# A change to a kernel

A Trainium2 kernel in raw Bass. Each change is traced through the code before it is run; then its result is given, and at the end why.

## The inputs

From the reference program:

~~~python
kernel_name = 'mk_seq_postln_d1_jaxref_r2_9bd3cb'
~~~

The reference program's inputs, by name, type and shape:

~~~text
L0_attn_x: float32 [4, 2048, 512]
L0_attn_band_importance: float32 [1, 1024]
L0_attn_Wq: float32 [512, 512]
L0_attn_bq: float32 [512]
L0_attn_Wk: float32 [512, 512]
L0_attn_bk: float32 [512]
L0_attn_Wv: float32 [512, 512]
L0_attn_bv: float32 [512]
L0_attn_Wo: float32 [512, 512]
L0_attn_bo: float32 [512]
L0_attn_gamma: float32 [512]
L0_attn_beta: float32 [512]
L0_ffn_weight: float32 [512, 512]
~~~

## The kernel

This version passes the check below. Parts that the changes do not touch are left out, as marked.

~~~python
from contextlib import ExitStack
import numpy as np
import concourse.bass as bass
from concourse import mybir
ALU = mybir.AluOpType
ACT = mybir.ActivationFunctionType
AX = mybir.AxisListType
F32 = mybir.dt.float32
F32R = mybir.dt.float32r
BF16 = mybir.dt.bfloat16
P = 128
NB, L, D = 4, 2048, 512
NH, HD = 16, 32
LBAND = 1024
TOPK = 3
HG = 4
NG = NH // HG
NS = NB * NG
IC = D // P
QB = 512
NQB = L // QB
NKC = L // P
UNITS = HG * (QB // P) * NQB
SCALE = 1.0 / float(np.sqrt(HD))
LN_EPS = 1e-5
MASKED = -2.0 ** 80
# ... lines 27 to 50 stand in the diff
def pair_steps(eng, step):
    step(0, 0, True, False)
    step(1, 1, True, True)
    with eng.Fori(0, (NPAIR - 2) // 2) as i:
        for par in range(2):
# ... lines 56 to 62 stand in the diff
            return ctx.enter_context(nc.sbuf_tensor(name, shape, dt))
# ... lines 64 to 74 stand in the diff
        wq = sb("wq", [P, IC, P])
        bias = sb("bias", [P, 3 * NG])
        hi = sb("hi", [P, 2, QB], F32R)
        lo = sb("lo", [P, 2, QB], F32R)
        umax = sb("umax", [P, UNITS // NQB, NQB])
        negm = sb("negm", [P, HG * NQB])
        msplit = sb("msplit", [P, 2 * HG * NQB])
        mhi = sb("mhi", [P, HG * NQB], F32R)
        mrow = sb("mrow", [2 * HG * NQB, P], F32R)
        ident = sb("ident", [P, P])
        identb = sb("identb", [P, P], BF16)
        ones = sb("ones", [P, P])
        hadm = sb("hadm", [P, P])
        ternT = sb("ternT", [P, IC, D], BF16)
        wscale = sb("wscale", [P, D])
        small = sb("small", [P, 64])
        band_buf = vst[0:1].rearrange("p a c d -> p (a c d)")[:, 0:2 * (LBAND + 8)].rearrange("p (a n) -> p a n", a=2)
        stats = sb("stats", [P, 2 * TPG, 6])
        mv = sb("mv", [P, 2 * TPG, 2])
        lnv = sb("lnv", [P, 2 * TPG, 4])
        qsc = sb("qsc", [P, TPG, 4])
        rows = prob[:].rearrange("p a b c -> p (a b) c")
# ... lines 97 to 99 left out
        tR = [[rows[:, 8 + 2 * i + t, :] for t in range(2)] for i in range(2)]
        tC = [hi[:, t, :].bitcast(F32) for t in range(2)]
# ... lines 102 to 115 stand in the diff
        band_row = rows[0:1, 8:10, :].rearrange("p a n -> p (a n)")
        band_all = band_buf[0:1, 0, :]
# ... lines 118 to 124 stand in the diff
        had_ld = sem("had_ld")
        bias_ld = sem("bias_ld")
        mask_ld = sem("mask_ld")
        wkv_ld = sem("wkv_ld")
# ... lines 129 to 135 stand in the diff
        c_st = sem("c_st")
        stk_ones = sem("stk_ones")
# ... lines 138 to 144 left out
        tern_c = sem("tern_c")
        kproj = sem("kproj")
        vproj = sem("vproj")
        qproj = sem("qproj")
        k_hi = sem("k_hi")
        k_lo = sem("k_lo")
        v_cp = sem("v_cp")
        q_hi = sem("q_hi")
        q_lo = sem("q_lo")
        msc = sem("msc")
        mred = sem("mred")
# ... lines 156 to 158 left out
        mcp = sem("mcp")
        sc = sem("sc")
        ex = sem("ex")
# ... lines 162 to 168 stand in the diff
        c_xb = sem("c_xb")
        c_xg = sem("c_xg")
# ... lines 171 to 187 left out
        k_stk = [sem("k_stk0"), sem("k_stk1")]
        xk_ld = [sem("xk_ld0"), sem("xk_ld1")]
        c_ldc = [sem(f"c_ldc{t}") for t in range(TPG)]
        c_ldx = [sem(f"c_ldx{t}") for t in range(TPG)]
# ... lines 192 to 249 stand in the diff
                        .then_inc(c_ldc[t], 16)
                def load_rows(k, t):
                    sp.dma_start(tX[t], x[bass.ds(b * L + k * (TPG * P) + t * P, P), :]).then_inc(c_ldx[t], 16)
# ... lines 253 to 260 left out
                def store(k, par, former=True):
                    if former:
                        sp.wait_ge(c_st, (b * NPAIR + k) * (TPG * 16))
                    for t in range(TPG):
                        sp.wait_ge(c_o, (b * NPAIR + k) * TPG + t + 1)
                        sp.dma_start(out[bass.ds(b * L + k * (TPG * P) + t * P, P), :], tA[par][t]).then_inc(c_st, 16)
# ... lines 267 to 280 left out
                wait_alone(sp, c_st, (b + 1) * (NPAIR * TPG * 16), passed)
            sp.dma_start(rows[0:1, 8:10, :], band.rearrange("a (b n) -> a b n", b=2)).then_inc(band_ld, 16)
            sp.dma_start(rows[:, 0:4, :], w_ffn.rearrange("(c p) n -> p c n", p=P)).then_inc(wf_ld, 16)
            load_w(wkv[:, 0], 1, 0).then_inc(wkv_ld, 16)
            load_w(wkv[:, 1], 2, 0).then_inc(wkv_ld, 16)
            load_w(wq[:], 0, 0).then_inc(wq_ld, 16)
            sp.dma_start(bias[:], bqkv).then_inc(bias_ld, 16)
            load_x(xk[:, 0], 0, 0).then_inc(xk_ld[0], 16)
            load_x(xk[:, 1], 0, 1).then_inc(xk_ld[1], 16)
            load_x(xq[:], 0, 0).then_inc(xq_ld, 16)
            sp.dma_start(hadm[:], had).then_inc(had_ld, 16)
            sp.sem_inc(cst, 16)
            sp.wait_ge(stk_ones, 4)
# ... lines 294 to 423 stand in the diff
                    def output_projection(t):
                        pe.wait_ge(c_ldc[t], (g + 1) * 16)
                        if tail:
                            pe.wait_ge(c_n1, g * TPG)
                        for h in range(NG):
                            mm = nc.tensor.matmul(ps_wo[t], tC[t][:, h * P:(h + 1) * P], wo_sb[:, h, :],
                                                  start=h == 0, stop=h == NG - 1)
                        mm.then_inc(c_wo, 1)
                    if head:
                        output_projection(0)
                    if tail:
                        for t in range(TPG):
                            pe.wait_ge(c_w, (g - 1) * TPG + t + 1)
                            for c in range(IC):
                                mm = nc.tensor.transpose(ps_t[t][:, c * P:(c + 1) * P], w[t][:, c * P:(c + 1) * P], ident[:])
                            mm.then_inc(c_wt, 1)
                            pe.wait_ge(c_wtc, (g - 1) * TPG + t + 1)
                            for c in range(IC):
                                mm = nc.tensor.matmul(ps_h[t][:, c * P:(c + 1) * P], a[t][:, c * P:(c + 1) * P], hadm[:],
                                                      start=True, stop=True)
                            mm.then_inc(c_h, 1)
                    if head:
                        output_projection(1)
                    if tail:
                        for t in range(TPG):
                            pe.wait_ge(c_q, (g - 1) * TPG + t + 1)
                            for c in range(IC):
                                mm = nc.tensor.transpose(ps_t[t].bitcast(BF16)[:, c * P:(c + 1) * P],
                                                         a[t].bitcast(BF16)[:, c * P:(c + 1) * P], identb[:])
                            mm.then_inc(c_qt, 1)
                        for t in range(TPG):
                            pe.wait_ge(c_qtc, (g - 1) * TPG + t + 1)
                            for c in range(IC):
                                mm = nc.tensor.matmul(ps_h[t], w[t].bitcast(BF16)[:, c * P:(c + 1) * P], ternT[:, c, :],
                                                      start=c == 0, stop=c == IC - 1)
                            mm.then_inc(c_ffn, 1)
                pair_steps(pe, step)
            pe.wait_ge(idf, 5)
# ... lines 462 to 531 stand in the diff
                    a, w = tA[1 - par], tW[1 - par]
                    former = (g - 1) * TPG
# ... lines 534 to 537 left out
                    if tail:
                        for t in range(TPG):
                            if not head:
                                act.wait_ge(c_st, (former - TPG) * 16)
                            act.wait_ge(c_wt, former + t + 1)
                            nc.scalar.activation(a[t], ps_t[t], ACT.Copy).then_inc(c_wtc, 1)
                        for t in range(TPG):
                            act.wait_ge(c_q1, former + t + 1)
                            act.wait_ge(c_h, former + t + 1)
                            nc.scalar.activation(a[t].bitcast(BF16)[:, 0:D], w[t], ACT.Copy, bias=-MAGIC).then_inc(c_q, 1)
                    if head:
                        roots(chain + 1, slice(0, TPG))
                    if tail:
                        for t in range(TPG):
                            act.wait_ge(c_qt, former + t + 1)
                            act.wait_ge(c_q, former + t + 1)
                            nc.scalar.activation(w[t].bitcast(BF16)[:, 0:D], ps_t[t].bitcast(BF16)[:, 0:D],
                                                 ACT.Copy).then_inc(c_qtc, 1)
                    roots(chain + 1 + head, slice(0 if head else TPG, 2 * TPG if tail else TPG))
                pair_steps(act, step)
            act.sem_inc(oz_cp, 1)
# ... lines 559 to 603 stand in the diff
                nc.vector.tensor_copy(mhi[:], negm[:]).then_inc(mstep, 1)
# ... lines 605 to 617 stand in the diff
                    g = b * NPAIR + k
# ... lines 619 to 622 left out
                    steps = [0]
                    def mark(ins):
                        steps[0] += 1
                        ins.then_inc(c_dve, 1)
                        return steps[0]
                    def own(k):
                        dve.wait_ge(c_dve, base + k)
                    def statistics(col, src):
                        k = mark(nc.vector.bn_stats(stats[:, col, :], src))
                        wait_alone(dve, c_dve, base + k, passed)
                        return mark(nc.vector.bn_aggr(mv[:, col, :], stats[:, col, :]))
                    def inverse_roots(last, number, cols):
                        own(last)
                        nc.vector.tensor_scalar(lnv[:, cols, 0], mv[:, cols, 1], LN_EPS, None, ALU.add).then_inc(c_ve, 1)
# ... lines 637 to 652 left out
                    if tail:
# ... lines 654 to 662 left out
                        for t in range(TPG):
                            own(mark(nc.vector.tensor_scalar(w0[t], ps_h[t], qsc[:, t, 2:3], 7.0, ALU.mult, ALU.min)))
                            nc.vector.tensor_scalar(w0[t], w0[t], -8.0, MAGIC, ALU.max, ALU.add).then_inc(c_q1, 1)
# ... lines 666 to 683 left out
                    if head:
                        for t in range(TPG):
                            normal(t, r[t]).then_inc(c_x1, 1)
                        for t in range(TPG):
                            dve.wait_ge(c_x1, g * TPG + t + 1)
                            a, s, half = r[t], tS[t], D // 2
# ... lines 690 to 707 left out
            nc.vector.tensor_reduce(band_s[:, 0:1], band_row, AX.X, ALU.max, negate=True).then_inc(band_mx, 1)
# ... lines 709 to 715 left out
            nc.vector.tensor_scalar(qmask[:, 0:LBAND], band_all2[:, 0:LBAND], FOUND, MASKED, ALU.is_equal, ALU.mult)\
                .then_inc(mask_ok, 1)
            dve.wait_ge(wf_ld, 16)
            step(nc.vector.tensor_reduce(small[:, 0:IC], wf, AX.X, ALU.add, apply_absolute_value=True))
            step(nc.vector.tensor_scalar(small[:, 0:IC], small[:, 0:IC], 1.0 / D, 1e-5, ALU.mult, ALU.max))
            step(nc.vector.tensor_scalar(small[:, 4:4 + IC], small[:, 0:IC], 0.5, None, ALU.mult))
            step(nc.vector.tensor_scalar(small[:, 8:8 + IC], small[:, 0:IC], -0.5, None, ALU.mult))
            dve.wait_ge(idf, 5)
            for oc in range(IC):
                step(nc.vector.tensor_scalar(neg, wf[:, oc], small[:, 8 + oc:9 + oc], None, ALU.is_lt))
                step(nc.vector.scalar_tensor_tensor(out=ternb[:, oc], in0=wf[:, oc], scalar=small[:, 4 + oc:5 + oc], in1=neg,
                                                    op0=ALU.is_gt, op1=ALU.subtract))
                ins = nc.vector.tensor_scalar(diag[:, oc * P:(oc + 1) * P], ident[:], small[:, oc:oc + 1], None, ALU.mult)
                if oc < IC - 1:
                    step(ins)
# ... lines 731 to 766 stand in the diff
                wait_alone(pool, c_par, (b + 1) * 64, passed)
                def add_bias(k, t, par):
                    pool.wait_ge(c_ldx[t], (b * NPAIR + k + 1) * 16)
                    nc.gpsimd.tensor_tensor(tR[par][t], tX[t], bob, ALU.add).then_inc(c_xb, 1)
                def add_beta(k, t):
                    pool.wait_ge(c_xb, (b * NPAIR + k) * TPG + t + 1)
                    nc.gpsimd.tensor_tensor(tS[t], tX[t], bet, ALU.add).then_inc(c_xg, 1)
                def step(k, par, more=True):
                    g = b * NPAIR + k
                    for t in range(TPG):
                        pool.wait_ge(c_n1, g * TPG + t + 1)
                        pool.wait_ge(c_xg, g * TPG + t + 1)
                        nc.gpsimd.tensor_tensor(tR[par][t], tR[par][t], gam, ALU.mult).then_inc(c_ng, 1)
# ... lines 780 to 791 left out
                with pool.Fori(0, (NPAIR - 2) // 2) as i:
# ... lines 793 to 801 left out
            pool.wait_ge(idf, 4)
# ... lines 803 to 821 stand in the diff
           L0_attn_Wo, L0_attn_bo, L0_attn_gamma, L0_attn_beta, L0_ffn_weight):
# ... lines 823 to 825 left out
    x = np.asarray(L0_attn_x).reshape(NB * L, D)
# ... lines 827 to 829 left out
    def interleave(a):
        return a.reshape(-1, NG, HG, HD).transpose(0, 1, 3, 2).reshape(a.shape)
    wq, wk, wv = (np.asarray(w).T for w in (L0_attn_Wq, L0_attn_Wk, L0_attn_Wv))
    bq, bk, bv = (np.asarray(v) for v in (L0_attn_bq, L0_attn_bk, L0_attn_bv))
    arrays = {
        "x": x,
        "xT": x.T,
# ... lines 837 to 852 left out
~~~

## The check

Each version is built for the chip and then run in the instruction-level simulator with its race detector on. The run must end, and the outputs must be finite and agree with the reference within bounds. A version can fail by a data race, a semaphore race, a deadlock, NaN or inf, wrong values, a read of memory that it has not written, or a refusal by the build. The simulator fills memory that was never written with NaN and refuses most reads of bytes that still belong to an earlier tile.

## Change 1, to the kernel above

~~~diff
--- before.py
+++ after.py
@@ -27,24 +27,32 @@
 MAGIC = 1.5 * 2.0 ** 23
 RMASK, RM0, RSTACK, RALL = 96, 97, 97, 99
 PAD, FOUND = -5.0, -7.0
-NPB = 4
+NPB = 6
 NSTK = 3 * 16
-POOL_CHUNKS = [0, 1, 2, 4, 5, 7, 8, 10, 11]
-NADD = len(POOL_CHUNKS) - 1
-ADD_OF = {c: max(i - 1, 0) for i, c in enumerate(POOL_CHUNKS)}
-PE_FIRST = next(c for c in range(NKC) if c not in POOL_CHUNKS)
-FIRST_UNITS = 1
+NBLK = NG * NQB
+NSB, NMB = 3, 3
+PE_SUMS = [2, 5, 8, 11, 14, 15]
+POOL_SUMS = [c for c in range(NKC) if c not in PE_SUMS]
+NADD = len(POOL_SUMS) - 1
+ADD_OF = {c: max(i - 1, 0) for i, c in enumerate(POOL_SUMS)}
+UNIT_CHUNKS = range(1, 14)
 TPG = 2
 NPAIR = L // P // TPG
 CHAINS = 2 * NPAIR + 1
 D_FIRST, D_BOTH, D_LAST = 28, 42, 19
 D_BATCH = D_FIRST + (NPAIR - 1) * D_BOTH + D_LAST
-def unit_steps():
-    places = [(c, i) for c in range(FIRST_UNITS, NKC - 1) for i in ((0, 1, 2, 2) if c in POOL_CHUNKS else (0, 1, 1, 2, 2, 3))]
-    steps = {}
+def unit_places():
+    places = {c: [[], [], [], []] for c in range(NKC)}
     for u in range(UNITS):
-        steps.setdefault(places[u * len(places) // UNITS], []).append(u)
-    return steps
+        c, k = divmod(u * 5 * len(UNIT_CHUNKS) // UNITS, 5)
+        places[UNIT_CHUNKS[c]][min(k, 3)].append(u)
+    return places
+def former_chunk(c):
+    if c >= NPB:
+        return c - NPB, False
+    return max(k for k in range(NKC) if k % NPB == c), True
+def block_of(eng, b, i):
+    return eng.Fori(b * NBLK + i, b * NBLK + i + 1)
 def wait_alone(eng, sem, value, passed):
     eng.wait_ge(sem, value)
     eng.sem_inc(passed, 1)
@@ -56,7 +64,7 @@
             step(i * 2 + (2 + par), par, True, True)
     step(NPAIR, 0, False, True)
 def build(nc, x, xT, wT, bqkv, woT, w_ffn, band, gamma, beta, bo, had, out):
-    units_at = unit_steps()
+    units_at = unit_places()
     ctxT = nc.dram_tensor("ctxT_dram", (NS, P, L), F32, kind="Internal").ap()
     with ExitStack() as ctx:
         def sb(name, shape, dt=F32):
@@ -64,11 +72,12 @@
         def sem(name):
             return ctx.enter_context(nc.semaphore(name))
         kst = [sb(f"kst{i}", [P, HG, L], F32R) for i in range(2)]
-        qcur = sb("qcur", [P, NQB, HG, QB], F32R)
-        qnew = sb("qnew", [P, HG, QB], F32R)
+        qst = [sb(f"qst{i}", [P, HG, QB], F32R) for i in range(2)]
         vst = sb("vst", [P, 2, NKC, P])
         prob = sb("prob", [P, NPB, HG, QB])
         acc = sb("acc", [P, HG, QB])
+        obuf = sb("obuf", [P, QB])
+        zinv = sb("zinv", [P, QB])
         xk = sb("xk", [P, 2, IC, QB])
         xq = sb("xq", [P, IC, QB])
         wkv = sb("wkv", [P, 2, IC, P])
@@ -102,14 +111,14 @@
         tX = [lo[:, t, :].bitcast(F32) for t in range(2)]
         wo_sb = vst[:, 1].rearrange("p c d -> p (c d)").rearrange("p (g n) -> p g n", g=IC)
         gam, bet, bob = acc[:, 0, :], acc[:, 1, :], acc[:, 2, :]
-        ps_s = ctx.enter_context(nc.psum_tensor("ps_s", [P, HG, QB], F32))
+        ps_s = ctx.enter_context(nc.psum_tensor("ps_s", [P, NSB, QB], F32))
         ps_o = ctx.enter_context(nc.psum_tensor("ps_o", [P, QB], F32))
         ps_z = ctx.enter_context(nc.psum_tensor("ps_z", [P, QB], F32))
-        ps_m = ctx.enter_context(nc.psum_tensor("ps_m", [P, 2, QB], F32))
+        ps_m = ctx.enter_context(nc.psum_tensor("ps_m", [P, NMB, QB], F32))
         ps_wo = [ps_s[:, t, :] for t in range(2)]
-        ps_h = [ps_s[:, 2 + t, :] for t in range(2)]
+        ps_h = [ps_s[:, 2, :], ps_m[:, 2, :]]
         ps_t = [ps_o[:, :], ps_z[:, :]]
-        zbuf, obuf = (prob[:, (NKC - 1) % NPB, h, :] for h in (2, 3))
+        ps_tern = [ps_s[:, 0, :], ps_s[:, 1, :], ps_s[:, 2, :], ps_m[:, 2, :]]
         wf = rows[:, 0:4, :]
         ternb = rows[:, 4:6, :].rearrange("p a n -> p (a n)").bitcast(BF16).rearrange("p (c n) -> p c n", c=IC)
         neg, diag = rows[:, 6, :], rows[:, 7, :]
@@ -118,7 +127,7 @@
         band_e, band_e_pad = band_all[:, 0:LBAND], band_all[:, LBAND:]
         band_all2 = band_buf[0:1, 1, :]
         band_s = small[0:1, 16:32]
-        qmask = qnew[0:1].rearrange("p h x -> p (h x)")
+        qmask = qst[0][0:1].rearrange("p h x -> p (h x)")
         passed = sem("passed")
         band_ld = sem("band_ld")
         wf_ld = sem("wf_ld")
@@ -129,7 +138,6 @@
         wq_ld = sem("wq_ld")
         xq_ld = sem("xq_ld")
         q_stk = sem("q_stk")
-        q_copy = sem("q_copy")
         q_cur = sem("q_cur")
         cst = sem("cst")
         c_par = sem("c_par")
@@ -162,7 +170,7 @@
         pv = sem("pv")
         padd = sem("padd")
         zdone = sem("zdone")
-        zinv = sem("zinv")
+        zrec = sem("zrec")
         oz_cp = sem("oz_cp")
         cnorm = sem("cnorm")
         cbias = sem("cbias")
@@ -192,58 +200,56 @@
         block = ctx.enter_context(nc.Block())
         @block.sync
         def _(sp):
-            def load_x(dst, stage, blk):
-                b = (stage >> 2) & (NB - 1)
-                return sp.dma_start(dst, xT.rearrange("(c p) t -> p c t", p=P)[:, :, bass.ds(b * L + blk * QB, QB)])
-            def load_w(dst, which, stage):
-                g = stage & (NG - 1)
-                return sp.dma_start(dst, wT[which].rearrange("(c p) n -> p c n", p=P)[:, :, bass.ds(g * P, P)])
+            def batch_of(b, blk):
+                return b if blk < NBLK or isinstance(b, int) else (b + 1) & (NB - 1)
+            def load_x(dst, batch, blk):
+                return sp.dma_start(dst, xT.rearrange("(c p) t -> p c t", p=P)[:, :, bass.ds(batch * L + blk * QB, QB)])
+            def load_w(dst, which, g):
+                return sp.dma_start(dst, wT[which].rearrange("(c p) n -> p c n", p=P)[:, :, g * P:(g + 1) * P])
             def stack(dst, parts, done):
                 for r, part in enumerate(parts):
                     sp.dma_start(dst[HD * r:HD * r + HD].bitcast(F32), part.bitcast(F32)).then_inc(done, 16)
-            def keys(stage, par):
+            def keys(stage, b, s):
+                par = s % 2
                 for t in range(NQB):
                     wait_alone(sp, vproj, stage * NQB + t + 1, passed)
                     if t < 2:
-                        load_x(xk[:, t], stage, t + 2).then_inc(xk_ld[t], 16)
+                        load_x(xk[:, t], batch_of(b, s * NQB), t + 2).then_inc(xk_ld[t], 16)
                     else:
-                        load_x(xk[:, t - 2], stage + 1, t - 2).then_inc(xk_ld[t - 2], 16)
+                        load_x(xk[:, t - 2], batch_of(b, (s + 1) * NQB), t - 2).then_inc(xk_ld[t - 2], 16)
                     sp.wait_ge(k_hi, stage * NQB + t + 1)
                     sp.wait_ge(k_lo, stage * NQB + t + 1)
                     stack(kst[par][:, :, t * QB:(t + 1) * QB], (hi[:, t % 2], lo[:, t % 2], hi[:, t % 2]),
                           k_stk[t % 2])
-                load_w(wkv[:, 0], 1, stage + 1).then_inc(wkv_ld, 16)
-                load_w(wkv[:, 1], 2, stage + 1).then_inc(wkv_ld, 16)
-            def queries(f):
+                load_w(wkv[:, 0], 1, (s + 1) % NG).then_inc(wkv_ld, 16)
+                load_w(wkv[:, 1], 2, (s + 1) % NG).then_inc(wkv_ld, 16)
+            def queries(f, b, k):
                 sp.wait_ge(q_hi, f + 1)
                 sp.wait_ge(q_lo, f + 1)
-                stack(qnew[:], (hi[:, 0], hi[:, 0], lo[:, 0]), q_stk)
-                load_x(xq[:], (f + 1) >> 2, (f + 1) & 3).then_inc(xq_ld, 16)
-                load_w(wq[:], 0, (f + 1) >> 2).then_inc(wq_ld, 16)
-            def copy(f, j):
-                sp.wait_ge(q_stk, (f + 1) * NSTK)
-                sp.dma_start(qcur[0:RMASK, bass.ds(j, 1)].rearrange("p a h x -> p (a h x)").bitcast(F32),
-                             qnew[0:RMASK].rearrange("p h x -> p (h x)").bitcast(F32)).then_inc(q_copy, 16)
-                wait_alone(sp, q_copy, (f + 1) * 16, passed)
-            def maxima(f, j):
+                stack(qst[k % 2], (hi[:, 0], hi[:, 0], lo[:, 0]), q_stk)
+                load_x(xq[:], batch_of(b, k + 1), (k + 1) % NQB).then_inc(xq_ld, 16)
+                load_w(wq[:], 0, (k + 1) // NQB % NG).then_inc(wq_ld, 16)
+            def maxima(f, k):
                 sp.wait_ge(mcp, f + 1)
                 for r in range(2):
-                    row = qcur[RM0 + r:RM0 + r + 1, bass.ds(j, 1)].rearrange("p a h x -> p (a h x)")
+                    row = qst[k % 2][RM0 + r:RM0 + r + 1].rearrange("p h x -> p (h x)")
                     sp.dma_start(row.bitcast(F32), mrow[HG * NQB * r:HG * NQB * (r + 1), :].bitcast(F32)).then_inc(q_cur, 16)
-            def store_context(n, stage, j):
+            def store_context(n, i, stage):
                 wait_alone(sp, cbias, n + 1, passed)
-                sp.dma_start(ctxT[bass.ds(stage, 1), :, bass.ds(j * QB, QB)].rearrange("s p l -> p (s l)"), obuf)\
+                j = i % NQB
+                sp.dma_start(ctxT[bass.ds(stage, 1), :, j * QB:(j + 1) * QB].rearrange("s p l -> p (s l)"), obuf[:])\
                     .then_inc(cst, 16)
             def tokens(b):
-                wait_alone(sp, pv, (b + 1) * (NG * NQB * NKC), passed)
-                sp.wait_ge(cst, (b + 1) * (NG * NQB * 16) + 16)
+                wait_alone(sp, pv, (b + 1) * (NBLK * NKC) + NKC, passed)
+                sp.wait_ge(zdone, (b + 1) * NBLK + 1)
+                sp.wait_ge(cst, (b + 1) * (NBLK * 16) + 16)
                 sp.dma_start(wo_sb, woT.rearrange("(g p) n -> p g n", p=P)).then_inc(c_par, 16)
                 sp.dma_start(gam, gamma.partition_broadcast(P)).then_inc(c_par, 16)
                 sp.dma_start(bet, beta.partition_broadcast(P)).then_inc(c_par, 16)
                 sp.dma_start(bob, bo.partition_broadcast(P)).then_inc(c_par, 16)
                 for t in range(2):
                     sp.wait_ge(k_stk[t], (b * NG + NG + 1) * (2 * NSTK))
-                sp.wait_ge(q_stk, (b * (NG * NQB) + NG * NQB + NQB + 1) * NSTK)
+                sp.wait_ge(q_stk, (b * NBLK + NBLK + 2) * NSTK)
                 def load_context(k, t):
                     sp.dma_start(tC[t].rearrange("p (g n) -> p g n", g=NG),
                                  ctxT.rearrange("s p l -> p s l")[:, bass.ds(b * NG, NG), bass.ds(k * (TPG * P) + t * P, P)])\
@@ -294,130 +300,118 @@
             sp.wait_ge(mask_ok, 2)
             for par in range(2):
                 for h in range(HG):
-                    sp.dma_start(kst[par][RMASK:RMASK + 1, h].bitcast(F32),
-                                 qnew[0:1].rearrange("p h x -> p (h x)").bitcast(F32)).then_inc(mask_ld, 16)
+                    sp.dma_start(kst[par][RMASK:RMASK + 1, h].bitcast(F32), qmask.bitcast(F32)).then_inc(mask_ld, 16)
             sp.wait_ge(mask_ld, 2 * HG * 16)
-            keys(0, 0)
-            queries(0)
-            with sp.Fori(0, NQB) as j:
-                copy(j, j)
-                queries(j + 1)
-                maxima(j, j)
+            keys(0, 0, 0)
+            queries(0, 0, 0)
+            maxima(0, 0)
+            queries(1, 0, 1)
             with sp.Fori(0, NB) as b:
-                with sp.Fori(0, NG // 2) as half:
-                    for par in range(2):
-                        stage = b * NG + half * 2 + par
-                        keys(stage + 1, 1 - par)
-                        with sp.Fori(0, NQB) as j:
-                            n = stage * NQB + j
-                            wait_alone(sp, sc, (n + 1) * (2 * NKC), passed)
-                            copy(n + NQB, j)
-                            queries(n + (NQB + 1))
-                            maxima(n + NQB, j)
-                            store_context(n, stage, j)
+                for i in range(NBLK):
+                    with block_of(sp, b, i) as n:
+                        s = i // NQB
+                        if i % NQB == 0:
+                            keys((n >> 2) + 1, (n >> 4) & (NB - 1), s + 1)
+                        maxima(n + 1, i + 1)
+                        wait_alone(sp, sc, (n + 1) * (HG * NKC), passed)
+                        queries(n + 2, (n >> 4) & (NB - 1), i + 2)
+                        store_context(n, i, (n >> 2) & (NS - 1))
                 tokens(b)
             sp.wait_ge(c_st, NS * NQB * 16)
             sp.wait_ge(wkv_ld, (NS + 2) * 32)
-            sp.wait_ge(wq_ld, ((NS + 1) * NQB + 2) * 16)
-            sp.wait_ge(xq_ld, ((NS + 1) * NQB + 2) * 16)
-            sp.wait_ge(q_cur, (NS + 1) * NQB * 32)
+            sp.wait_ge(wq_ld, (NS * NQB + 3) * 16)
+            sp.wait_ge(xq_ld, (NS * NQB + 3) * 16)
+            sp.wait_ge(q_cur, (NS * NQB + 1) * 32)
             for t in range(2):
                 sp.wait_ge(xk_ld[t], (NS + 1) * 32 + 16)
         @block.tensor
         def _(pe):
-            def keys(stage, par, first=False):
+            def keys(stage, n=None):
                 pe.wait_ge(wkv_ld, (stage + 1) * 32)
                 for t in range(NQB):
                     pe.wait_ge(xk_ld[t % 2], stage * 32 + (t // 2 + 1) * 16)
                     if t > 0:
                         pe.wait_ge(k_lo, stage * NQB + t)
-                    elif not first:
-                        pe.wait_ge(q_lo, stage * NQB + 1)
+                    elif n is not None:
+                        pe.wait_ge(q_lo, n + 2)
                     for c in range(IC):
                         mm = nc.tensor.matmul(ps_m[:, 0, :], wkv[:, 0, c], xk[:, t % 2, c], start=c == 0, stop=c == IC - 1)
                     mm.then_inc(kproj, 1)
                     if t > 0:
                         pe.wait_ge(v_cp, stage * NQB + t)
-                    elif not first:
-                        pe.wait_ge(mcp, stage * NQB)
+                    elif n is not None:
+                        pe.wait_ge(mcp, n + 1)
                     for u in range(QB // P):
                         for c in range(IC):
                             mm = nc.tensor.matmul(ps_m[:, 1, u * P:(u + 1) * P], xk[:, t % 2, c, u * P:(u + 1) * P],
                                                   wkv[:, 1, c], start=c == 0, stop=c == IC - 1)
                     mm.then_inc(vproj, 1)
-            def queries(f, first=False):
+                pe.wait_ge(k_lo, (stage + 1) * NQB)
+                pe.wait_ge(v_cp, (stage + 1) * NQB)
+            def queries(f):
                 pe.wait_ge(wq_ld, (f + 1) * 16)
                 pe.wait_ge(xq_ld, (f + 1) * 16)
-                if first:
-                    pe.wait_ge(k_lo, NQB)
-                else:
-                    pe.wait_ge(mred, f * UNITS)
                 for c in range(IC):
                     mm = nc.tensor.matmul(ps_m[:, 0, :], wq[:, c], xq[:, c], start=c == 0, stop=c == IC - 1)
                 mm.then_inc(qproj, 1)
-            def unit(u, f, stage, par, first=False):
+            def unit(u, f, k, stage=None):
                 if u == 0:
                     pe.wait_ge(q_stk, (f + 1) * NSTK)
-                    for t in range(2):
-                        pe.wait_ge(k_stk[t], (stage + 1) * (2 * NSTK))
-                    pe.wait_ge(v_cp, (stage + 1) * NQB)
-                elif u == 1 and not first:
-                    pe.wait_ge(mcp, f)
-                elif u >= 2:
-                    pe.wait_ge(mred, f * UNITS + u - 1)
+                    if stage is not None:
+                        for t in range(2):
+                            pe.wait_ge(k_stk[t], (stage + 1) * (2 * NSTK))
+                elif u >= NMB:
+                    pe.wait_ge(mred, f * UNITS + u - NMB + 1)
                 m, kb = divmod(u, NQB)
                 h, qt = divmod(m, QB // P)
-                nc.tensor.matmul(ps_m[:, u % 2, :], qnew[0:RSTACK, h, qt * P:(qt + 1) * P],
-                                 kst[par][0:RSTACK, h, kb * QB:(kb + 1) * QB], start=True, stop=True).then_inc(msc, 1)
+                nc.tensor.matmul(ps_m[:, u % NMB, :], qst[k % 2][0:RSTACK, h, qt * P:(qt + 1) * P],
+                                 kst[k // NQB % 2][0:RSTACK, h, kb * QB:(kb + 1) * QB], start=True, stop=True).then_inc(msc, 1)
             def maxima_to_rows(f, first=False):
                 if not first:
                     pe.wait_ge(q_cur, f * 32)
                 pe.wait_ge(mneg, f + 1)
                 nc.tensor.transpose(ps_m[0:2 * HG * NQB, 1, 0:P], msplit[:], ident[:]).then_inc(mtr, 1)
-            def scores(c, p, par, j):
-                for h in (2 * p, 2 * p + 1):
-                    mm = nc.tensor.matmul(ps_s[:, h, :], kst[par][0:RALL, h, c * P:(c + 1) * P],
-                                          qcur[0:RALL, bass.ds(j, 1), h, :].rearrange("p a x -> p (a x)"),
-                                          start=True, stop=True)
-                mm.then_inc(sc, 1)
+            def score(n, i, c, h, head=False):
+                if c == 0 and h == 0:
+                    pe.wait_ge(q_cur, (n + 1) * 32)
+                if not head or h >= NSB:
+                    pe.wait_ge(ex, n * (HG * NKC) + (HG * c + h - NSB + 1))
+                nc.tensor.matmul(ps_s[:, (i * HG * NKC + HG * c + h) % NSB, :], kst[i // NQB % 2][0:RALL, h, c * P:(c + 1) * P],
+                                 qst[i % 2][0:RALL, h, :], start=True, stop=True).then_inc(sc, 1)
             def column_sums(src, first, last):
                 for h in range(HG):
                     mm = nc.tensor.matmul(ps_z[HD * h:HD * h + HD, :], ones[:, 0:HD], src[:, h, :], start=first, stop=last)
                 return mm
-            def attend(n, f, stage, par, j):
-                pe.wait_ge(q_copy, (n + 1) * 16)
-                pe.wait_ge(q_cur, (n + 1) * 32)
-                scores(0, 0, par, j)
-                scores(0, 1, par, j)
+            def attend(n, i):
                 for c in range(NKC):
-                    if c == NKC - 1:
-                        queries(f + 1)
-                    for p in range(2):
-                        pe.wait_ge(ex, n * (2 * NKC) + 2 * c + p + 1)
+                    for h in range(HG):
                         if c < NKC - 1:
-                            scores(c + 1, p, par, j)
-                        for u in units_at.get((c, p), ()):
-                            unit(u, f, stage + 1, 1 - par)
+                            score(n, i, c + 1, h)
+                        elif i < NBLK - 1:
+                            score(n + 1, i + 1, 0, h)
+                        for u in units_at[c][h]:
+                            unit(u, n + 1, i + 1, (n >> 2) + 1 if i % NQB == NQB - 1 else None)
+                    if c == NKC - 2:
+                        maxima_to_rows(n + 1)
+                        queries(n + 2)
                     if c == 0:
-                        pe.wait_ge(oz_cp, n * 2 + 1)
+                        pe.wait_ge(oz_cp, n + 1)
+                    pe.wait_ge(ex, n * (HG * NKC) + HG * c + HG)
                     for h in range(HG):
-                        mm = nc.tensor.matmul(ps_o[HD * h:HD * h + HD, :], vst[:, par, c, HD * h:HD * h + HD],
+                        mm = nc.tensor.matmul(ps_o[HD * h:HD * h + HD, :], vst[:, i // NQB % 2, c, HD * h:HD * h + HD],
                                               prob[:, c % NPB, h, :], start=c == 0, stop=c == NKC - 1)
-                    if c in POOL_CHUNKS:
-                        mm.then_inc(pv, 1)
-                    for u in units_at.get((c, 2), ()):
-                        unit(u, f, stage + 1, 1 - par)
-                    if c not in POOL_CHUNKS:
-                        column_sums(prob[:, c % NPB], c == PE_FIRST, False).then_inc(pv, 1)
-                    for u in units_at.get((c, 3), ()):
-                        unit(u, f, stage + 1, 1 - par)
-                maxima_to_rows(f)
-                pe.wait_ge(padd, (n + 1) * NADD)
+                    if c in PE_SUMS:
+                        if c == PE_SUMS[0]:
+                            pe.wait_ge(zrec, n + 1)
+                        mm = column_sums(prob[:, c % NPB], c == PE_SUMS[0], False)
+                    mm.then_inc(pv, 1)
+                pe.wait_ge(padd, n * NADD + 2 * NADD)
                 column_sums(acc, False, True).then_inc(zdone, 1)
             def tokens(b):
                 pe.wait_ge(c_par, (b + 1) * 64)
-                pe.wait_ge(oz_cp, (b + 1) * (2 * NG * NQB) + 1)
-                wait_alone(pe, mcp, (b + 1) * (NG * NQB) + NQB, passed)
+                pe.wait_ge(oz_cp, (b + 1) * NBLK + 1)
+                pe.wait_ge(zrec, (b + 1) * NBLK + 1)
+                wait_alone(pe, mcp, (b + 1) * NBLK + 1, passed)
                 def step(k, par, head, tail):
                     g = b * NPAIR + k
                     a, w = tA[1 - par], tW[1 - par]
@@ -462,70 +456,78 @@
             pe.wait_ge(tern_ok, 1)
             for c in range(IC):
                 for oc in range(IC):
-                    nc.tensor.transpose(ps_s[:, c, :].bitcast(BF16)[:, oc * P:(oc + 1) * P],
+                    nc.tensor.transpose(ps_tern[c].bitcast(BF16)[:, oc * P:(oc + 1) * P],
                                         ternb[:, oc, c * P:(c + 1) * P], identb[:])
             for oc in range(IC):
                 mm = nc.tensor.matmul(ps_o[:, oc * P:(oc + 1) * P], ones[:], diag[:, oc * P:(oc + 1) * P], start=True, stop=True)
             mm.then_inc(tern_t, 1)
             pe.wait_ge(mask_ld, 2 * HG * 16)
             pe.wait_ge(tern_c, 5)
-            keys(0, 0, first=True)
-            queries(0, first=True)
-            with pe.Fori(0, NQB) as j:
-                for u in range(UNITS):
-                    unit(u, j, 0, 0, first=True)
-                queries(j + 1)
-                maxima_to_rows(j, first=True)
-                wait_alone(pe, q_cur, (j + 1) * 32, passed)
+            pe.sem_inc(pv, NKC)
+            pe.sem_inc(zdone, 1)
+            keys(0)
+            queries(0)
+            for u in range(UNITS):
+                unit(u, 0, 0, 0)
+            maxima_to_rows(0, first=True)
+            queries(1)
             with pe.Fori(0, NB) as b:
-                with pe.Fori(0, NG // 2) as half:
-                    for par in range(2):
-                        stage = b * NG + half * 2 + par
-                        keys(stage + 1, 1 - par)
-                        with pe.Fori(0, NQB) as j:
-                            n = stage * NQB + j
-                            attend(n, n + NQB, stage, par, j)
+                for i in range(NBLK):
+                    with block_of(pe, b, i) as n:
+                        if i == 0:
+                            for h in range(HG):
+                                score(n, 0, 0, h, head=True)
+                        if i % NQB == 0:
+                            keys((n >> 2) + 1, n)
+                        attend(n, i)
                 tokens(b)
                 wait_alone(pe, c_st, (b + 1) * (NPAIR * TPG * 16), passed)
         @block.scalar
         def _(act):
-            def bias_of(which, stage):
-                return bias[:, bass.ds((stage & (NG - 1)) + which * NG, 1)]
-            def keys(stage, par, first=False):
+            def bias_of(which, s):
+                g = s % NG
+                return bias[:, which * NG + g:which * NG + g + 1]
+            def keys(stage, s, n=None):
                 for t in range(NQB):
-                    if t == 0 and not first:
-                        act.wait_ge(q_stk, (stage * NQB + 1) * NSTK)
+                    if t == 0 and n is not None:
+                        act.wait_ge(q_stk, (n + 2) * NSTK)
                     if t >= 2:
                         act.wait_ge(k_stk[t % 2], stage * (2 * NSTK) + NSTK)
-                    wait_alone(act, kproj, stage * NQB + t + 1, passed)
-                    nc.scalar.activation(hi[:, t % 2], ps_m[:, 0, :], ACT.Identity, bias=bias_of(1, stage)).then_inc(k_hi, 1)
+                    act.wait_ge(kproj, stage * NQB + t + 1)
+                    nc.scalar.activation(hi[:, t % 2], ps_m[:, 0, :], ACT.Identity, bias=bias_of(1, s)).then_inc(k_hi, 1)
                     act.wait_ge(vproj, stage * NQB + t + 1)
-                    nc.scalar.activation(vst[:, par, t * (QB // P):(t + 1) * (QB // P), :].rearrange("p c d -> p (c d)"),
+                    nc.scalar.activation(vst[:, s % 2, t * (QB // P):(t + 1) * (QB // P), :].rearrange("p c d -> p (c d)"),
                                          ps_m[:, 1, :], ACT.Copy).then_inc(v_cp, 1)
-            def queries(f):
-                wait_alone(act, qproj, f + 1, passed)
-                nc.scalar.activation(hi[:, 0], ps_m[:, 0, :], ACT.Identity, bias=bias_of(0, f >> 2)).then_inc(q_hi, 1)
+            def queries(f, k):
+                act.wait_ge(qproj, f + 1)
+                nc.scalar.activation(hi[:, 0], ps_m[:, 0, :], ACT.Identity, bias=bias_of(0, k // NQB)).then_inc(q_hi, 1)
             def maxima_rows(f):
                 act.wait_ge(mtr, f + 1)
                 nc.scalar.activation(mrow[:], ps_m[0:2 * HG * NQB, 1, 0:P], ACT.Copy).then_inc(mcp, 1)
-            def attend(n, f):
-                for c in range(NKC):
-                    for p in range(2):
-                        act.wait_ge(sc, n * (2 * NKC) + 2 * c + p + 1)
-                        if c >= NPB and p == 0:
-                            act.wait_ge(pv, n * NKC + c - NPB + 1)
-                            if c - NPB in POOL_CHUNKS:
-                                act.wait_ge(padd, n * NADD + ADD_OF[c - NPB] + 1)
-                        if c == (NKC - 1) % NPB and p == 1:
-                            act.wait_ge(cst, (n + 1) * 16)
-                        nc.scalar.activation(prob[:, c % NPB, 2 * p:2 * p + 2, :], ps_s[:, 2 * p:2 * p + 2, :],
-                                             ACT.Exp, scale=SCALE).then_inc(ex, 1)
-                queries(f + 1)
-                act.wait_ge(pv, (n + 1) * NKC)
-                nc.scalar.activation(obuf, ps_o[:], ACT.Copy).then_inc(oz_cp, 1)
-                maxima_rows(f)
-                act.wait_ge(zdone, n + 1)
-                nc.scalar.activation(zbuf, ps_z[:], ACT.Copy).then_inc(oz_cp, 1)
+            def exponential(n, i, c, h):
+                act.wait_ge(sc, n * (HG * NKC) + HG * c + h + 1)
+                if h == 0:
+                    k, before = former_chunk(c)
+                    act.wait_ge(pv, n * NKC + k + 1 + (0 if before else NKC))
+                    if k in POOL_SUMS:
+                        act.wait_ge(padd, n * NADD + ADD_OF[k] + 1 + (0 if before else NADD))
+                nc.scalar.activation(prob[:, c % NPB, h, :], ps_s[:, (i * HG * NKC + HG * c + h) % NSB, :],
+                                     ACT.Exp, scale=SCALE).then_inc(ex, 1)
+            def attend(n, i, stage):
+                for c in range(1, NKC):
+                    for h in range(HG):
+                        exponential(n, i, c, h)
+                        if c == NKC - 1 and h == 1:
+                            maxima_rows(n + 1)
+                if i % NQB == 0:
+                    act.wait_ge(k_stk[0], (stage + 2) * (2 * NSTK))
+                queries(n + 2, i + 2)
+                if i < NBLK - 1:
+                    for h in range(HG):
+                        exponential(n + 1, i + 1, 0, h)
+                act.wait_ge(pv, n * NKC + 2 * NKC)
+                act.wait_ge(cst, (n + 1) * 16)
+                nc.scalar.activation(obuf[:], ps_o[:], ACT.Copy).then_inc(oz_cp, 1)
             def tokens(b):
                 def step(k, par, head, tail):
                     g = b * NPAIR + k
@@ -559,45 +561,46 @@
             act.wait_ge(band_mx, 1)
             nc.scalar.activation(band_e, band_row, ACT.Exp, bias=band_s[:, 0:1], accum_out=band_s[:, 1:2]).then_inc(band_ex, 1)
             act.wait_ge(bias_ld, 16)
-            keys(0, 0, first=True)
+            keys(0, 0)
             act.wait_ge(k_stk[0], 2 * NSTK)
-            queries(0)
-            with act.Fori(0, NQB) as j:
-                queries(j + 1)
-                maxima_rows(j)
+            queries(0, 0)
+            maxima_rows(0)
+            queries(1, 1)
             with act.Fori(0, NB) as b:
-                with act.Fori(0, NG // 2) as half:
-                    for par in range(2):
-                        stage = b * NG + half * 2 + par
-                        keys(stage + 1, 1 - par)
-                        with act.Fori(0, NQB) as j:
-                            n = stage * NQB + j
-                            attend(n, n + NQB)
+                for i in range(NBLK):
+                    with block_of(act, b, i) as n:
+                        if i == 0:
+                            for h in range(HG):
+                                exponential(n, 0, 0, h)
+                        if i % NQB == 0:
+                            keys((n >> 2) + 1, i // NQB + 1, n)
+                        attend(n, i, n >> 2)
                 tokens(b)
                 wait_alone(act, c_st, (b + 1) * (NPAIR * TPG * 16), passed)
         @block.vector
         def _(dve):
-            def bias_of(which, stage):
-                return bias[:, bass.ds((stage & (NG - 1)) + which * NG, 1)]
-            def low_part(dst, high, which, stage):
-                return nc.vector.scalar_tensor_tensor(out=dst, in0=ps_m[:, 0, :], scalar=bias_of(which, stage),
+            def bias_of(which, s):
+                g = s % NG
+                return bias[:, which * NG + g:which * NG + g + 1]
+            def low_part(dst, high, which, s):
+                return nc.vector.scalar_tensor_tensor(out=dst, in0=ps_m[:, 0, :], scalar=bias_of(which, s),
                                                       in1=high.bitcast(F32), op0=ALU.add, op1=ALU.subtract)
-            def keys(stage, first=False):
+            def keys(stage, s, n=None):
                 for t in range(NQB):
-                    if t == 0 and not first:
-                        dve.wait_ge(q_stk, (stage * NQB + 1) * NSTK)
+                    if t == 0 and n is not None:
+                        dve.wait_ge(q_stk, (n + 2) * NSTK)
                     dve.wait_ge(k_hi, stage * NQB + t + 1)
                     if t >= 2:
                         dve.wait_ge(k_stk[t % 2], stage * (2 * NSTK) + NSTK)
-                    low_part(lo[:, t % 2], hi[:, t % 2], 1, stage).then_inc(k_lo, 1)
-            def queries(f):
+                    low_part(lo[:, t % 2], hi[:, t % 2], 1, s).then_inc(k_lo, 1)
+            def queries(f, k):
                 dve.wait_ge(q_hi, f + 1)
-                low_part(lo[:, 0], hi[:, 0], 0, f >> 2).then_inc(q_lo, 1)
+                low_part(lo[:, 0], hi[:, 0], 0, k // NQB).then_inc(q_lo, 1)
             def maxima(f):
                 for u in range(UNITS):
                     dve.wait_ge(msc, f * UNITS + u + 1)
                     m, kb = divmod(u, NQB)
-                    nc.vector.tensor_reduce(umax[:, m, kb:kb + 1], ps_m[:, u % 2, :], AX.X, ALU.max).then_inc(mred, 1)
+                    nc.vector.tensor_reduce(umax[:, m, kb:kb + 1], ps_m[:, u % NMB, :], AX.X, ALU.max).then_inc(mred, 1)
                 dve.wait_ge(mred, (f + 1) * UNITS)
                 nc.vector.tensor_reduce(negm[:], umax[:], AX.X, ALU.max, negate=True).then_inc(mstep, 1)
                 dve.wait_ge(mstep, f * 2 + 1)
@@ -605,13 +608,10 @@
                 dve.wait_ge(mstep, f * 2 + 2)
                 nc.vector.tensor_copy(msplit[:, 0:HG * NQB], mhi[:].bitcast(F32))
                 nc.vector.tensor_tensor(msplit[:, HG * NQB:], negm[:], mhi[:].bitcast(F32), ALU.subtract).then_inc(mneg, 1)
-            def normalise(n, stage):
-                dve.wait_ge(oz_cp, n * 2 + 3)
-                nc.vector.reciprocal(zbuf, zbuf).then_inc(zinv, 1)
-                dve.wait_ge(zinv, n + 1)
-                nc.vector.tensor_tensor(obuf, obuf, zbuf, ALU.mult).then_inc(cnorm, 1)
-                dve.wait_ge(cnorm, n + 1)
-                nc.vector.tensor_scalar(obuf, obuf, bias_of(2, stage), None, ALU.add).then_inc(cbias, 1)
+            def inverse_sums(n):
+                dve.wait_ge(cbias, n + 1)
+                dve.wait_ge(zdone, n + 2)
+                nc.vector.reciprocal(zinv[:], ps_z[:]).then_inc(zrec, 1)
             def tokens(b):
                 wait_alone(dve, c_par, (b + 1) * 64, passed)
                 def step(k, par, head, tail):
@@ -731,36 +731,42 @@
             ins.then_inc(tern_ok, 1)
             dve.wait_ge(tern_t, 1)
             for c in range(IC):
-                nc.vector.tensor_copy(ternT[:, c, :], ps_s[:, c, :].bitcast(BF16)[:, 0:D]).then_inc(tern_c, 1)
+                nc.vector.tensor_copy(ternT[:, c, :], ps_tern[c].bitcast(BF16)[:, 0:D]).then_inc(tern_c, 1)
             nc.vector.tensor_copy(wscale[:], ps_o[:]).then_inc(tern_c, 1)
             dve.wait_ge(bias_ld, 16)
-            keys(0, first=True)
-            queries(0)
-            with dve.Fori(0, NQB) as j:
-                maxima(j)
-                queries(j + 1)
+            dve.sem_inc(zrec, 1)
+            keys(0, 0)
+            queries(0, 0)
+            maxima(0)
+            queries(1, 1)
             with dve.Fori(0, NB) as b:
-                with dve.Fori(0, NG // 2) as half:
-                    for par in range(2):
-                        stage = b * NG + half * 2 + par
-                        keys(stage + 1)
-                        with dve.Fori(0, NQB) as j:
-                            n = stage * NQB + j
-                            maxima(n + NQB)
-                            queries(n + (NQB + 1))
-                            normalise(n, stage)
+                for i in range(NBLK):
+                    with block_of(dve, b, i) as n:
+                        if i % NQB == 0:
+                            keys((n >> 2) + 1, i // NQB + 1, n)
+                        maxima(n + 1)
+                        queries(n + 2, i + 2)
+                        inverse_sums(n)
                 tokens(b)
                 wait_alone(dve, c_st, (b + 1) * (NPAIR * TPG * 16), passed)
         @block.gpsimd
         def _(pool):
+            def normalise(n, i):
+                pool.wait_ge(oz_cp, n + 2)
+                pool.wait_ge(zrec, n + 2)
+                nc.gpsimd.tensor_tensor(obuf[:], obuf[:], zinv[:], ALU.mult).then_inc(cnorm, 1)
+                pool.wait_ge(cnorm, n + 1)
+                g = 2 * NG + i // NQB
+                nc.gpsimd.tensor_scalar(obuf[:], obuf[:], 1.0, bias[:, g:g + 1], ALU.mult, ALU.add).then_inc(cbias, 1)
             def attend(n):
-                for i in range(NADD):
-                    c = POOL_CHUNKS[i + 1]
-                    pool.wait_ge(ex, n * (2 * NKC) + 2 * c + 2)
-                    if i == 0:
-                        a = prob[:, POOL_CHUNKS[0] % NPB]
+                for k in range(NADD):
+                    c = POOL_SUMS[k + 1]
+                    pool.wait_ge(ex, n * (HG * NKC) + HG * c + HG)
+                    if k == 0:
+                        pool.wait_ge(zdone, n + 1)
+                        a = prob[:, POOL_SUMS[0] % NPB]
                     else:
-                        pool.wait_ge(padd, n * NADD + i)
+                        pool.wait_ge(padd, n * NADD + NADD + k)
                         a = acc[:]
                     nc.gpsimd.tensor_tensor(acc[:], a, prob[:, c % NPB], ALU.add).then_inc(padd, 1)
             def tokens(b):
@@ -803,19 +809,24 @@
             nc.gpsimd.tensor_copy(identb[:], ident[:]).then_inc(idf, 1)
             pool.wait_ge(idf, 5)
             nc.gpsimd.memset(qmask[:, LBAND:].bitcast(F32), 0.0).then_inc(mask_ok, 1)
-            nc.gpsimd.memset(qcur[RMASK:RALL].bitcast(F32), 1.0).then_inc(stk_ones, 1)
-            pool.wait_ge(stk_ones, 1)
-            nc.gpsimd.memset(qnew[RMASK:RSTACK].bitcast(F32), 1.0).then_inc(stk_ones, 1)
+            for i in range(2):
+                if i > 0:
+                    pool.wait_ge(stk_ones, i)
+                nc.gpsimd.memset(qst[i][RMASK:RALL].bitcast(F32), 1.0).then_inc(stk_ones, 1)
             for i in range(2):
                 pool.wait_ge(stk_ones, 2 + i)
                 nc.gpsimd.memset(kst[i][RMASK:RALL].bitcast(F32), 1.0).then_inc(stk_ones, 1)
             pool.wait_ge(stk_ones, 4)
             pool.wait_ge(mask_ok, 2)
+            pool.sem_inc(padd, NADD)
             with pool.Fori(0, NB) as b:
-                with pool.Fori(0, NG) as g:
-                    stage = b * NG + g
-                    with pool.Fori(0, NQB) as j:
-                        attend(stage * NQB + j)
+                for i in range(NBLK):
+                    with block_of(pool, b, i) as n:
+                        if i > 0:
+                            normalise(n - 1, i - 1)
+                        attend(n)
+                        if i == NBLK - 1:
+                            normalise(n, i)
                 tokens(b)
                 wait_alone(pool, c_st, (b + 1) * (NPAIR * TPG * 16), passed)
 def kernel(L0_attn_x, L0_attn_band_importance, L0_attn_Wq, L0_attn_bq, L0_attn_Wk, L0_attn_bk, L0_attn_Wv, L0_attn_bv,
~~~

### Trace

1. The hunks, in the diff's order.
   - Constants: `NPB` 4→6, `NSB = NMB = 3`, `PE_SUMS`/`POOL_SUMS` replace `POOL_CHUNKS`, plus new `unit_places`, `former_chunk` and `block_of`.
   - SBUF: `qcur`/`qnew` become `qst[2]`; `obuf` and `zinv` become separate tensors; `prob` grows.
   - PSUM: `ps_s` has 3 banks, `ps_m` 3, `ps_o` and `ps_z` one each; `ps_h` and `ps_tern` use `ps_m[:, 2]`.
   - Semaphores: `q_copy` goes, and `zinv` becomes `zrec`.
   - SP: `keys`, `queries`, `maxima`, `store_context` and `tokens` are re-indexed.
   - PE: `keys`, `unit`, `score` and `attend` are rewritten, with initial increments of `pv` and `zdone`.
   - ACT: one exponential per head, `obuf` copied from `ps_o`, one `oz_cp` per block.
   - DVE: `inverse_sums` replaces `normalise`, with an initial `zrec` increment.
   - Pool: takes `normalise`, with an initial `padd` increment and new memsets.

2. Space. `qcur` plus `qnew` was 32+8 KiB per partition, and `qst` is 16. `prob` grows from 32 to 48 KiB, and `obuf` and `zinv` add 4. The net change is −4 KiB, so SBUF closes. PSUM is 3+1+1+3 = 8 banks, exactly the 8 of the Trainium skill's PSUM page.

3. Do the `ps_s` slots line up? `score` and `exponential` both use `(i*64 + 4c + h) % 3`. The wait is `ex >= n*64 + 4c + h - 2`, so global score G waits for exponential G−3. For n=0, c=0, h=3 that is ex>=1, and ACT runs `exponential(0,0,0,0)` at i=0 first. For c=15, h=3 it is ex>=61. The next block's index (i+1)*64 continues the count. This closes.

4. Can a `prob` slot be overwritten early? With `pv` starting at 16, chunk k of block n brings it to 16n+16+k+1. Chunk 0 of the next block follows chunk 12 (`former_chunk(0)` = 12), chunk 3 follows 15, and chunk 15 follows 9. `padd` starts at NADD=9 and `ADD_OF` gives the add that consumes the chunk. Both offsets agree.

5. Maximum units: 64 units over 65 places put u=0..63 in chunks 1 to 13. Unit u>=3 waits `mred >= f*64 + u - 2`, which covers unit u−3 in the same bank. At u=1 the old `mcp` wait is gone. However, u=0 waits `q_stk >= (f+1)*NSTK`, and SP issues `queries(f)` only after `maxima(f-1)` has waited for `mcp`. The reuse of bank 1 closes. `maxima_to_rows(n+1)` waits for `mneg`, so `queries(n+2)` may write bank 0.

6. `qst` reuse: SP waits `sc >= (n+1)*64` before `queries(n+2)` overwrites `qst[i%2]`, so the scores of block n have finished reading it. Rows 97 and 98 are written after `mcp`, while units read only rows 0 to 96. The new `qmask` row is copied into `kst` and `mask_ld` is awaited before the first stack. This closes.

7. The new output path, block 0. The relevant lines are:
   - PE: `pe.sem_inc(zdone, 1)`, then `column_sums(acc, False, True).then_inc(zdone, 1)`. After block 0, zdone = 2.
   - ACT: `nc.scalar.activation(obuf[:], ps_o[:], ACT.Copy).then_inc(oz_cp, 1)`, on top of `act.sem_inc(oz_cp, 1)`. After block 0, oz_cp = 2. Its `cst >= 16` is met by `sp.sem_inc(cst, 16)`.
   - DVE: `dve.sem_inc(zrec, 1)` gives zrec = 1. `inverse_sums(0)` then runs `dve.wait_ge(cbias, n + 1)`, which is cbias>=1, then `zdone >= 2`, and only then the reciprocal that makes zrec 2.
   - Pool: `normalise(0, 0)`, called in block 1 before `attend`, waits `oz_cp >= 2` and `pool.wait_ge(zrec, n + 2)`, which is zrec>=2. Its last instruction is the one with `.then_inc(cbias, 1)`.

8. Who can bring cbias to 1 before `inverse_sums(0)`? The only printed increment after the change is at the end of `normalise`, so cbias becomes 1 only once `normalise(0)` ends. That needs zrec=2, and zrec=2 needs the reciprocal that stands behind cbias>=1. DVE waits on Pool and Pool waits on DVE.

9. Could an unprinted line give `cbias` an initial count, as the other semaphores have? `store_context` still reads `wait_alone(sp, cbias, n + 1, passed)`. In the passing code the increment came from the last step of the DVE `normalise`, so block n brings it to n+1 with no initial count. A starting 1 would have let SP store `obuf` before its bias was added, in a version that passes. The printed initial increments are on `pv`, `zdone`, `zrec`, `padd`, `oz_cp` and `cst`. So cbias starts at 0.

10. How far do the others run? In block 1, PE reaches c=2, the first of `PE_SUMS`, and waits `zrec >= 2`, so it stops too. Pool stands in `normalise(0)` before its adds. ACT soon lacks `pv`. DVE never reaches `maxima` of the next block. SP sits in `store_context(0)` on cbias>=1. No engine holds an increment that could free the cycle. The waits depend on counts alone, so timing changes nothing.

11. Remaining places. Pool's `tensor_tensor` and `tensor_scalar` use only SBUF (`obuf`, `zinv`, `bias`), so the skill's bar on Pool access to PSUM is not broken. The DVE reciprocal reads one PSUM input. `acc` reuse waits `zdone >= n+1` at k==0, and `ps_z` reuse waits `zrec >= n+1`. `tokens` on SP waits for zdone and `cst`. None of these fails before block 0's output path.

12. Weighing. Slots, banks and stack reuse hold where traced. The wait for `cbias >= n + 1` inside `inverse_sums(n)` asks for the normalisation that itself needs this call's result. It blocks at n=0 on every schedule, before any output row is produced. The forecast is that the run stops with all engines waiting.

Verdict before the run: it deadlocks (chance of passing: 2 in 100).

### Result

The version deadlocked.

~~~text
DeadlockException: Deadlock detected!
simulate(): machine quiescent with 9 timeline(s) still parked — deadlock:
  Core 0: DVE waits for PL, PL waits for DVE.
  The program has branches, so an instruction said to be still to come may never run.
  Core 0: DVE is stuck at I-20011 (EventSemaphore, just before kernel.py:614): cbias (Sem145) is 0 and must be >= 1. PL I-25494 (TensorScalarPtr, kernel.py:760) would add 1, but comes 1 instruction after I-25492, where PL is stuck; 15 more instructions would add to it.
  Core 0: PL is stuck at I-25492 (TensorTensor, kernel.py:757): zrec (Sem142) is 1 and must be >= 2. DVE I-20012 (Reciprocal, kernel.py:614) would add 1, but comes 1 instruction after I-20011, where DVE is stuck; 15 more instructions would add to it.
  Core 0: PE is stuck at I-2729 (Matmult, kernel.py:367): mred (Sem132) is 128 and must be >= 129. DVE I-19738 (TensorReduce, kernel.py:603) adds 1 on each pass of its loop, and DVE is stuck in that loop at I-20011; 1023 more instructions would add to it.
  Core 0: SP is stuck at I-226 (EventSemaphore, just before kernel.py:240): cbias (Sem145) is 0 and must be >= 1. PL I-25494 (TensorScalarPtr, kernel.py:760) would add 1, but comes 1 instruction after I-25492, where PL is stuck; 15 more instructions would add to it.
  Core 0: ACT is stuck a
~~~

## Trying a fix

Step 8 found it: DVE's `cbias` 0 of 1 and PL's `zrec` 1 of 2 are its circle. A repair must guard only `zinv`'s former reader, `normalise(n - 1)`, whose end makes `cbias` n; `inverse_sums(n)` must therefore wait for n.

~~~diff
--- before.py
+++ after.py
@@ -610,5 +610,5 @@
                 nc.vector.tensor_tensor(msplit[:, HG * NQB:], negm[:], mhi[:].bitcast(F32), ALU.subtract).then_inc(mneg, 1)
             def inverse_sums(n):
-                dve.wait_ge(cbias, n + 1)
+                dve.wait_ge(cbias, n)
                 dve.wait_ge(zdone, n + 2)
                 nc.vector.reciprocal(zinv[:], ps_z[:]).then_inc(zrec, 1)
~~~

At n=0 the wait passes at once, so `zrec` reaches 2 and `normalise(0)` can run. Later, `cbias >= n` still puts the reciprocal after the last read of `zinv`, and the next increment of `cbias` needs this reciprocal. SP's wait for n+1 rightly stays. The remaining risk is a fault in the later blocks or in `tokens`, which the stopped run never reached; the printed counts there agree. Chance of passing: 87 in 100.

The patched version passed the check.

The pass confirms the lowered count in the simulator; the patched version was not run on a chip. The patch cures the fault. The try's "must therefore wait for n" is too strict, because by the printed code `zdone >= n + 2` already guards `zinv`. Pool waits for `cnorm >= n` inside `normalise(n - 1)`, after its read of `zinv` and before the adds of `attend(n)`. PE waits for all those adds through `padd` before it raises `zdone` to n+2. Removing the `cbias` wait from `inverse_sums` would therefore also break the circle and leave the read ordered (not run). No overlap and no part of the change is given up, and no other printed wait needs mending. The forecast's "later blocks or in `tokens`, which the stopped run never reached" is false for block 1: PE and Pool had already stopped inside it.

## Why change 1 failed

The deciding rule is the code's own semaphore arithmetic: a wait that guards a buffer against its former reader counts the trips before this one, and block 0 has none. Before the change, DVE alone inverted `zbuf` and multiplied by it, so its reciprocal had no other engine's read of the inverse to await. A chip would hang too: the Trainium skill's page on debugging hangs names an unsatisfiable set of semaphore waits as a usual cause (not run on a chip).

The trace in hindsight. The forecast was right. Steps 7 to 9 decided it.

Step 10 is false where it says "PE reaches c=2, the first of `PE_SUMS`, and waits `zrec >= 2`". PE stops earlier, on `mred` 128 against 129. That is f=2, u=3, since 2*64+3-3+1 = 129. In block 1 this unit is placed at chunk 1, h=3, because 3*65//64 = 3. DVE's blocked maxima cause that stop.

SP's stop on `cbias` is confirmed. The message is cut at ACT, but by the code the step's "ACT soon lacks `pv`" is false too. PE stops after the scores of chunk 2 of block 1, so `sc` stands at 64+12 = 76, and ACT's exponential for chunk 3 first waits for `sc` >= 77, while the `pv` >= 32 it would need next is already met. The pass of the patched version settles in the simulator the slot, bank and stack doubts closed in steps 3 to 6.

To carry over. When a chain is split over two engines and a wait for the previous trip's consumer guards a buffer, put n=0 into both counts: the wait needs a value one lower, or an initial increment with every other waiter on that semaphore shifted to match. Where another chain of waits already orders the former reader, the wait can also be left out.
